# A change to a kernel

A Trainium2 kernel in raw Bass. Each change is traced through the code before it is run; then its result is given, and at the end why.

## The inputs

From the reference program:

~~~python
kernel_name = 'mk_vit_tower_postln_d1_tok_img256_r4_409163'
~~~

The reference program's inputs, by name, type and shape:

~~~text
x: float32 [8, 64, 128, 64]
L0_tok_W: float32 [64, 1152]
L0_ffn_router_w: float32 [8, 64]
L0_ffn_w1: float32 [8, 64, 64]
L0_ffn_b1: float32 [8, 64]
L0_ffn_w2: float32 [8, 64, 64]
L0_ffn_b2: float32 [8, 64]
~~~

## The kernel

This version passes the check below.

~~~python
import math
from contextlib import ExitStack
import numpy as np
import concourse.bass as bass
from concourse import mybir
F32 = mybir.dt.float32
F16 = mybir.dt.float16
BF16 = mybir.dt.bfloat16
ALU = mybir.AluOpType
ACT = mybir.ActivationFunctionType
AX = mybir.AxisListType
B, C, T, V = 8, 64, 128, 64
PATCH, STRIDE = 16, 8
NP = (T + STRIDE - PATCH) // STRIDE + 1
NM = T // STRIDE
NF = 2 * (PATCH // 2 + 1)
D = 64
E = 8
HALF = STRIDE // 2
BP = B // 2
NT = BP * NP
NTOK = 128 * NT
QC = 1024
NQ = NTOK // QC
PAIRS = NT // 2
LATE_SPLITS = {2: 5, 6: 6, 10: 7}
NPAIR = E // 2
G = 8
NG = NT // G
CH = 4
NCH = G // CH
WIDE = NPAIR * 128 + E + D
XR = 3
XLEN = NM * HALF * V
CONSTS = 128 + HALF * NF + E + D + 2 * G
def constants():
    c = np.zeros((128, CONSTS + NPAIR * 128), np.float32)
    c[:, 0:128] = np.eye(128)
    for half in range(2):
        for s in range(HALF):
            for f in range(PATCH // 2 + 1):
                a = 2 * math.pi * f * (HALF * half + s) / PATCH
                c[64 * half:64 * half + 64, 128 + NF * s + f] = math.cos(a) / math.sqrt(PATCH)
                c[64 * half:64 * half + 64, 128 + NF * s + NF // 2 + f] = -math.sin(a) / math.sqrt(PATCH)
    at = 128 + HALF * NF
    c[:, at:at + E] = np.arange(E) - E
    at += E
    for row in range(128):
        c[row, at + row % 64] = 1.0
    at += D
    c[:, at:at + G] = -0.5
    c[:, at + G:at + 2 * G] = math.e
    for e in range(E):
        for part in range(2):
            c[part * E + e, CONSTS + 64 * e:CONSTS + 64 * e + 64] = 1.0
    return c
def tower(nc, x, W, router_w, w1, b1, w2, b2, consts, out):
    ctx = ExitStack()
    with ctx:
        def sb(name, shape, dt):
            return ctx.enter_context(nc.sbuf_tensor(name, shape, dt))
        def sem(name):
            return ctx.enter_context(nc.semaphore(name))
        cst = sb("cst", [128, CONSTS], F32)
        ident = cst[:, 0:128]
        dft = cst[:, 128:128 + HALF * NF].rearrange("p (s g) -> p s g", s=HALF)
        at = 128 + HALF * NF
        enum = cst[:, at:at + E]
        at += E
        both = cst[:, at:at + D]
        minus_half = cst[:, at + D:at + D + G]
        euler = cst[:, at + D + G:at + D + 2 * G]
        ident16 = sb("ident16", [128, 128], F16)
        sel = sb("sel", [2 * E, NPAIR * 128], F16)
        weff = sb("weff", [128, HALF, 128], F32)
        xedge = sb("xedge", [128, B, V], F32)
        ring = sb("ring", [128, XR * XLEN], F32)
        xring = ring[:, :].rearrange("p (r m s v) -> p r m s v", r=XR, m=NM, s=HALF)
        probs = ring[:, 0:4 * QC].rearrange("p (i q) -> p i q", i=4)
        probs_lo = ring[:, 4 * QC:6 * QC].bitcast(F16).rearrange("p (i q) -> p i q", i=4)
        sums = sb("sums", [128, B * (NM + 1) * V], F32)
        prod = sums[:, :].rearrange("p (b m c v) -> p b m c v", b=BP, m=NM + 1, c=2)
        outT = sums[:, 0:NTOK]
        wres = sums[:, (NQ - 1) * QC:(NQ - 1) * QC + 2 * WIDE].rearrange("p (i k) -> p i k", i=2)
        big = sb("big", [128, 3 * NTOK // 2], F32)
        fT = [big[:, i * NTOK // 2:(i + 1) * NTOK // 2].bitcast(F16) for i in range(3)]
        h = sb("h", [128, NT, D], F32)
        f = sb("f", [128, NT, D], F32)
        wraw = f[0:D, 0:2 * NF, :].rearrange("o (g h) c -> o g h c", h=2)
        wdft = [h[:, NF * s:NF * s + NF, :] for s in range(3)] + [f[:, 2 * NF:3 * NF, :]]
        wpar = f[:, 3 * NF:3 * NF + 2 * HALF, :].rearrange("p (i s) o -> p i s o", i=2)
        fs = sb("fs", [128, NT, 2 * D], F16)
        sel_f = fs[0:2 * E, 0:2 * NPAIR * 128 // (2 * D), :].rearrange("p j o -> p (j o)").bitcast(F32)
        squares = sb("squares", [128, 2, G, D], F32)
        wpad = sb("wpad", [128, 128], F32)
        stat = sb("stat", [128, 8, NT], F32)
        rowsum = sb("rowsum", [128, NQ * NT], F32)
        rtmp = sb("rtmp", [128, 12, G * E], F32)
        rsmall = sb("rsmall", [128, 8, G], F32)
        wall = sb("wall", [128, WIDE], F32)
        wp = sb("wp", [128, 3, WIDE], BF16)
        w2s = sb("w2s", [128, NPAIR, D], F32)
        b1s = sb("b1s", [128, NPAIR], F32)
        hT = fT[0]
        combT = sb("combT", [2 * E, 2, G * 128], F16)
        late = ring[:, 0:15 * 512].rearrange("p (i t) -> p i t", t=512)
        hid, hidc, yT, att = late[:, 0:4], late[:, 4:8], late[:, 8:10], late[:, 10]
        sq_g, sq_h, sq_o = (late[:, 11 + i, :].rearrange("p (j o) -> p j o", o=D) for i in range(3))
        combine = late[:, 14, :].bitcast(F16)[:, 0:2 * G * 2 * E].rearrange("p (i j e) -> p i j e", i=2, e=2 * E)
        ps = ctx.enter_context(nc.psum_tensor("ps", [128, 4096], F32))
        def bank(i, n=1):
            return ps[:, 512 * i:512 * (i + n)]
        s_cst, s_self, s_wg, s_xe, s_w, s_w1r = (sem(n) for n in ("s_cst", "s_self", "s_wg", "s_xe", "s_w", "s_w1r"))
        s_xb = [sem(f"s_x{i}") for i in range(XR)]
        s_id16, s_zero, s_split, s_wp = (sem(n) for n in ("s_id16", "s_zero", "s_split", "s_wp"))
        s_wfold, s_weff, s_fold, s_sqf, s_wpad = (sem(n) for n in ("s_wfold", "s_weff", "s_fold", "s_sqf", "s_wpad"))
        s_prod, s_prodev, s_tr, s_h, s_pad, s_padev = (sem(n) for n in ("s_prod", "s_prodev", "s_tr", "s_h", "s_pad", "s_padev"))
        s_ss, s_rt, s_fs, s_ftr, s_ftev, s_ftev2 = (sem(n) for n in ("s_ss", "s_rt", "s_fs", "s_ftr", "s_ftev", "s_ftev2"))
        s_sc, s_pr, s_lo, s_pv, s_oev = (sem(n) for n in ("s_sc", "s_pr", "s_lo", "s_pv", "s_oev"))
        (s_at, s_att, s_g, s_gsq, s_ss1, s_rn, s_gn, s_res, s_mean, s_cen, s_hsq, s_var, s_rstd, s_ln, s_hhi, s_hs,
         s_htr, s_htev, s_lg, s_gap, s_route, s_centred, s_exp, s_comb, s_ctr, s_cev, s_up, s_gelu, s_ex, s_hc, s_dn, s_yev, s_y, s_z,
         s_mean2, s_cen2, s_osq, s_var2, s_rstd2, s_fin, s_out) = (sem(n) for n in (
             "s_at", "s_att", "s_g", "s_gsq", "s_ss1", "s_rn", "s_gn", "s_res", "s_mean", "s_cen", "s_hsq", "s_var",
             "s_rstd", "s_ln", "s_hhi", "s_hs", "s_htr", "s_htev", "s_lg", "s_gap", "s_route", "s_centred", "s_exp", "s_comb", "s_ctr",
             "s_cev", "s_up", "s_gelu", "s_ex", "s_hc", "s_dn", "s_yev", "s_y", "s_z", "s_mean2", "s_cen2", "s_osq",
             "s_var2", "s_rstd2", "s_fin", "s_out"))
        s_ch = [sem(f"s_ch{i}") for i in range(6)]
        block = ctx.enter_context(nc.Block())
        def chained(eng, s, base=0):
            n = [0]
            def then(ins):
                n[0] += 1
                ins.then_inc(s, 1)
                eng.wait_ge(s, base + n[0])
            return then
        x_h = x.rearrange("b c (m h s) v -> b h c m (s v)", m=NM, h=2)
        out_t = out.rearrange("(bp b2) (v n) o -> bp b2 v n o", b2=2, n=NP)
        @block.sync
        def _(sp):
            for half in range(2):
                sp.dma_start(wraw[:, :, half, :], W.rearrange("o (g c) -> o g c", c=C)).then_inc(s_wg, 16)
            for b in range(B):
                for half in range(2):
                    if b >= XR:
                        sp.wait_ge(s_prod, b - XR + 1)
                    sp.dma_start(xring[64 * half:64 * half + 64, b % XR, :, :, :].rearrange("p m s v -> p m (s v)"),
                                 x_h[b, half]).then_inc(s_xb[b % XR], 16)
            for g in range(NG):
                sp.wait_ge(s_fin, g + 1)
                n0 = g * G % NP
                for b2 in range(2):
                    sp.dma_start(out_t[g * G // NP, b2, :, n0:n0 + G, :],
                                 h[64 * b2:64 * b2 + 64, g * G:(g + 1) * G, :]).then_inc(s_out, 16)
            sp.wait_ge(s_out, 16 * 2 * NG)
        @block.gpsimd
        def _(pool):
            pool.memset(wall[:, :], 0.0).then_inc(s_zero, 1)
            pool.wait_ge(s_zero, 1)
            for half in range(2):
                rows = slice(64 * half, 64 * half + 64)
                pool.dma_start(xedge[rows], x[:, :, T - 1, :].rearrange("b c v -> c b v")).then_inc(s_xe, 16)
                pool.dma_start(wall[rows, 0:512].rearrange("p (e k) -> p e k", e=E),
                               w1.rearrange("e d k -> d e k")).then_inc(s_w, 16)
                with nc.allow_non_contiguous_dma(reason="512 floats"):
                    pool.dma_start(wall[rows, 512:512 + E], router_w.rearrange("e d -> d e")).then_inc(s_w, 16)
                pool.dma_start(wall[half * E:half * E + E, 512 + E:], b2).then_inc(s_w, 16)
                pool.dma_start(w2s[rows], w2[half:E:2].rearrange("i k o -> k i o")).then_inc(s_w1r, 16)
                with nc.allow_non_contiguous_dma(reason="512 floats"):
                    pool.dma_start(b1s[rows], b1[half:E:2].rearrange("i k -> k i")).then_inc(s_w1r, 16)
            pool.wait_ge(s_cst, 16)
            nc.gpsimd.tensor_copy(ident16[:, :], ident).then_inc(s_id16, 1)
            pool.wait_ge(s_self, 16)
            nc.gpsimd.tensor_copy(sel[:, :], sel_f).then_inc(s_id16, 1)
            gt = nc.gpsimd.tensor_tensor
            def sl(n):
                return slice(n * G, n * G + G)
            for i in range(NG):
                pool.wait_ge(s_ss, i + 1)
                gt(stat[:, 2, sl(i)], stat[:, 1, sl(i)], minus_half, ALU.pow).then_inc(s_rt, 1)
            pool.wait_ge(s_w, 96)
            then = chained(pool, s_split)
            then(nc.gpsimd.tensor_copy(wp[:, 0, :], wall[:, :]))
            then(gt(wres[:, 0, :], wall[:, :], wp[:, 0, :], ALU.subtract))
            then(nc.gpsimd.tensor_copy(wp[:, 1, :], wres[:, 0, :]))
            then(gt(wres[:, 1, :], wres[:, 0, :], wp[:, 1, :], ALU.subtract))
            nc.gpsimd.tensor_copy(wp[:, 2, :], wres[:, 1, :]).then_inc(s_wp, 1)
            def wide(v):
                return v.unsqueeze(2).to_broadcast([128, G, D])
            def rsqrt(dst, src, n):
                return gt(stat[:, dst, sl(n)], stat[:, src, sl(n)], minus_half, ALU.pow)
            def slot(g, s):
                x, y, q, z = g + 3, g + 2, g + 1, g - 1
                if 0 <= q < NG and s == 3:
                    pool.wait_ge(s_gap, q + 1)
                    gt(rsmall[:, 3, :], euler, rsmall[:, 2, :], ALU.pow).then_inc(s_exp, 1)
                if x < NG and s == 3:
                    pool.wait_ge(s_ss1, x + 1)
                    rsqrt(1, 0, x).then_inc(s_rn, 1)
                if x < NG and s == 5:
                    pool.wait_ge(s_gn, x + 1)
                    gt(h[:, sl(x), :], h[:, sl(x), :], f[:, sl(x), :], ALU.add).then_inc(s_res, 1)
                if x < NG and s == 7:
                    pool.wait_ge(s_mean, x + 1)
                    gt(h[:, sl(x), :], h[:, sl(x), :], wide(stat[:, 2, sl(x)]), ALU.subtract).then_inc(s_cen, 1)
                if 0 <= y < NG and s == 2:
                    pool.wait_ge(s_var, y + 1)
                    rsqrt(7, 3, y).then_inc(s_rstd, 1)
                if 0 <= y < NG and s == 4:
                    pool.wait_ge(s_hhi, y + 1)
                    gt(fs[:, sl(y), D:2 * D], h[:, sl(y), :], fs[:, sl(y), 0:D], ALU.subtract).then_inc(s_hs, 1)
                if 0 <= z < NG and s == 6:
                    pool.wait_ge(s_mean2, z + 1)
                    gt(h[:, sl(z), :], h[:, sl(z), :], wide(stat[:, 2, sl(z)]), ALU.subtract).then_inc(s_cen2, 1)
                if 1 <= z <= NG and s == 0:
                    pool.wait_ge(s_var2, z)
                    rsqrt(7, 3, z - 1).then_inc(s_rstd2, 1)
            for g in range(-3, NG + 3):
                for s in range(8):
                    slot(g, s)
        @block.tensor
        def _(pe):
            mm = nc.tensor.matmul
            pe.wait_ge(s_cst, 16)
            pe.wait_ge(s_wg, 32)
            for g in range(NF):
                last = mm(ps[:, D * g:D * g + D], wraw[:, g, :, :].rearrange("o h c -> o (h c)"), ident[0:D, 0:D],
                          is_transpose=True, start=True, stop=True)
            last.then_inc(s_wfold, 1)
            pe.wait_ge(s_weff, 1)
            def products(b):
                pe.wait_ge(s_xb[b % XR], 32 * (b // XR + 1))
                if b >= 2:
                    pe.wait_ge(s_prodev, b - 1)
                for q in range(2):
                    for s in range(HALF):
                        last = mm(bank(2 * (b % 2) + q).rearrange("p (m v) -> p m v", v=V), weff[:, s, :],
                                  xring[:, b % XR, 8 * q:8 * q + 8, s, :], start=(s == 0), stop=(s == HALF - 1))
                last.then_inc(s_prod, 1)
            def tokens(i):
                bp, n0 = i // 2, 8 * (i % 2)
                pe.wait_ge(s_prodev, 2 * bp + 2)
                pe.wait_ge(s_padev, 1)
                if i >= 1:
                    pe.wait_ge(s_h, i)
                for k in range(8):
                    for s in range(2):
                        last = mm(bank(4 + s)[:, 64 * k:64 * k + 64],
                                  prod[64 * s:64 * s + 64, bp, n0 + k + s, :, :].rearrange("p c v -> p (c v)"),
                                  ident[64 * s:64 * s + 64, 64 * s:64 * s + 64], is_transpose=True, start=True, stop=True)
                last.then_inc(s_tr, 1)
            def split_transposes(i):
                pe.wait_ge(s_fs, i + 1)
                for kind in range(3):
                    n = 3 * i + kind
                    if n >= 2:
                        before = n - 2
                        pe.wait_ge(*((s_ftev, before // 3 + 1) if before % 3 == 2 else
                                     (s_ftev2, 2 * (before // 3) + before % 3 + 1)))
                    dst = bank(6 + n % 2).bitcast(F16)
                    for k in range(8):
                        j = 8 * i + k
                        if kind == 0:
                            last = mm(dst[:, 128 * k:128 * k + 128], fs[:, j, :], ident16[:, :], is_transpose=True,
                                      start=True, stop=True)
                        else:
                            for rows in (0, 64):
                                last = mm(dst[rows:rows + 64, 128 * k:128 * k + 128],
                                          fs[:, j, 64 * (kind - 1):64 * kind], ident16[:, :], is_transpose=True,
                                          start=True, stop=True)
                    last.then_inc(s_ftr, 1)
            for b in range(B):
                products(b)
                if b == 1:
                    pe.wait_ge(s_xe, 32)
                    pe.wait_ge(s_wpad, 1)
                    mm(bank(7).rearrange("p (b v) -> p b v", v=V), wpad[:, :], xedge[:, :, :],
                       start=True, stop=True).then_inc(s_pad, 1)
                if b >= 2:
                    tokens(b - 2)
                if b >= 4:
                    if b == 4:
                        pe.wait_ge(s_id16, 2)
                    split_transposes(b - 4)
            tokens(B - 2)
            split_transposes(4)
            tokens(B - 1)
            def scores(k, q0):
                for half in range(2):
                    for i in (1, 2):
                        last = mm(bank(2 * (k % 2) + half), fT[0][:, 128 * k:128 * k + 128],
                                  fT[i][:, bass.ds(q0 + 512 * half, 512)], start=(i == 1), stop=(i == 2))
                last.then_inc(s_sc, 1)
            def weighted(t, first_probs):
                pe.wait_ge(s_pr, first_probs + 2 * t + 2)
                for e in range(2):
                    k = 2 * t + e
                    for half in range(2):
                        mm(bank(4 + half), fs[:, k, :],
                           probs[:, 2 * (t % 2) + e, :].bitcast(BF16)[:, 1024 * half + 1:1024 * half + 1024:2],
                           start=(k == 0), stop=False, skip_group_check=True)
                pe.wait_ge(s_lo, first_probs + 2 * t + 2)
                for half in range(2):
                    for e in range(2):
                        k = 2 * t + e
                        last = mm(bank(4 + half)[64 * e:64 * e + 64, :], fs[:, k, 0:64],
                                  probs_lo[:, 2 * (t % 2) + e, 512 * half:512 * half + 512],
                                  start=False, stop=(k >= NT - 2), skip_group_check=True)
                last.then_inc(s_pv, 1)
                return last
            pe.wait_ge(s_prodev, B)
            pe.wait_ge(s_ftev, 1)
            pe.wait_ge(s_ftev2, 2)
            scores(0, 0)
            scores(1, 0)
            def chunk(q, last_chunk):
                first = isinstance(q, int) and q == 0
                for t in range(PAIRS):
                    if first and t in LATE_SPLITS:
                        split_transposes(LATE_SPLITS[t])
                    if first and t % 4 == 3 and t < PAIRS - 1:
                        pe.wait_ge(s_ftev, (t + 1) // 4 + 1)
                        pe.wait_ge(s_ftev2, 2 * ((t + 1) // 4) + 2)
                    if first and t == 0:
                        pe.wait_ge(s_h, NG)
                    if t < PAIRS - 1 or not last_chunk:
                        nk, nq = (2 * t + 2, q * QC) if t < PAIRS - 1 else (0, (q + 1) * QC)
                        for e in range(2):
                            pe.wait_ge(s_pr, q * NT + 2 * t + 1 + e)
                            scores(nk + e, nq)
                    if t == 0 and not (isinstance(q, int) and q == 0):
                        pe.wait_ge(s_oev, q)
                    weighted(t, q * NT)
            chunk(0, False)
            with pe.Fori(1, NQ - 1) as q:
                chunk(q, False)
            chunk(NQ - 1, True)
            pe.wait_ge(s_oev, NQ)
            pe.wait_ge(s_wp, 1)
            pe.wait_ge(s_w1r, 64)
            def attention_tokens(x):
                if x >= 1:
                    pe.wait_ge(s_att, x)
                for k in range(G):
                    last = mm(bank(0)[:, D * k:D * k + D], outT[:, 128 * (G * x + k):128 * (G * x + k) + 128], both,
                              start=True, stop=True)
                last.then_inc(s_at, 1)
            def token_transposes(y):
                pe.wait_ge(s_hs, y + 1)
                if y >= 2:
                    pe.wait_ge(s_cev, y - 1)
                if y >= 1:
                    pe.wait_ge(s_centred, y)
                for k in range(G):
                    last = mm(bank(1).bitcast(F16)[:, 128 * k:128 * k + 128], fs[:, G * y + k, :], ident16[:, :],
                              is_transpose=True, start=True, stop=True)
                last.then_inc(s_htr, 1)
            def router_logits(y):
                pe.wait_ge(s_htev, y + 1)
                for k in range(G):
                    for part in range(3):
                        last = mm(bank(1)[:, E * k:E * k + E], hT[:, 128 * (G * y + k):128 * (G * y + k) + 128],
                                  wp[:, part, 512:512 + E], start=(part == 0), stop=(part == 2))
                last.then_inc(s_lg, 1)
            def combine_transposes(y):
                pe.wait_ge(s_comb, y + 1)
                pe.wait_ge(s_centred, min(y + 2, NG))
                for k in range(G):
                    last = mm(bank(1).bitcast(F16)[0:2 * E, 128 * k:128 * k + 128], combine[:, y % 2, k, :],
                              ident16[:, :], is_transpose=True, start=True, stop=True)
                last.then_inc(s_ctr, 1)
            def up(u):
                n, i = u // NPAIR, u % NPAIR
                if u >= 2:
                    pe.wait_ge(s_gelu, u - 1)
                for part in range(3):
                    last = mm(bank(2 + u % 2), wp[:, part, 128 * i:128 * i + 128], hT[:, 512 * n:512 * n + 512],
                              start=(part == 0), stop=(part == 2))
                last.then_inc(s_up, 1)
            def expand(u):
                n, i = u // NPAIR, u % NPAIR
                pe.wait_ge(s_cev, n // NCH + 1)
                if u >= 2:
                    pe.wait_ge(s_hc, u - 1)
                t0 = 512 * (n % NCH)
                mm(bank(4 + u % 2), sel[:, 128 * i:128 * i + 128], combT[:, n // NCH % 2, t0:t0 + 512],
                   start=True, stop=True).then_inc(s_ex, 1)
            def down(u):
                n, i = u // NPAIR, u % NPAIR
                if i == 0 and n >= 1:
                    pe.wait_ge(s_yev, n)
                pe.wait_ge(s_hc, u + 2)
                for e in range(2):
                    last = mm(bank(6)[64 * e:64 * e + 64, :], w2s[:, i + e, :], hidc[:, (u + e) % 4, :],
                              start=(i == 0), stop=(i == 2), skip_group_check=True)
                last.then_inc(s_dn, 1)
            def result(n):
                pe.wait_ge(s_yev, n + 1)
                if n >= 1:
                    pe.wait_ge(s_z, n)
                for k in range(CH):
                    dst = bank(7)[:, D * k:D * k + D]
                    mm(dst, yT[:, n % 2, 128 * k:128 * k + 128], both, start=True, stop=False)
                    t0 = 512 * (n % NCH) + 128 * k
                    for part in range(3):
                        last = mm(dst, combT[:, n // NCH % 2, t0:t0 + 128], wp[0:2 * E, part, 512 + E:],
                                  start=False, stop=(part == 2))
                last.then_inc(s_y, 1)
            for g in range(-3, NG + 1):
                for s in range(8):
                    u = 8 * g + s
                    if s == 0 and g + 3 < NG:
                        attention_tokens(g + 3)
                    if s == 0 and 0 <= g < NG:
                        combine_transposes(g)
                    if 0 <= u < 8 * NG:
                        up(u)
                    if 1 <= u <= 8 * NG:
                        expand(u - 1)
                    if u >= 4 and u % 2 == 0 and u - 4 < 8 * NG:
                        down(u - 4)
                    if u >= 7 and u % 4 == 3 and (u - 7) // 4 < 2 * NG:
                        result((u - 7) // 4)
                    if s == 5 and 0 <= g + 2 < NG:
                        token_transposes(g + 2)
                    if s == 6 and 0 <= g + 2 < NG:
                        router_logits(g + 2)
        @block.scalar
        def _(act):
            a = nc.scalar.activation
            act.dma_start(cst[:, :], consts[:, 0:CONSTS]).then_inc(s_cst, 16)
            act.dma_start(sel_f, consts[0:2 * E, CONSTS:]).then_inc(s_self, 16)
            def h_squares(i):
                act.wait_ge(s_h, i + 1)
                if i >= 2:
                    act.wait_ge(s_ss, i - 1)
                a(squares[:, i % 2], h[:, G * i:G * i + G, :], ACT.Square).then_inc(s_sqf, 1)
            def split_out(i):
                act.wait_ge(s_ftr, 3 * i + 3)
                a(fT[2][:, 1024 * i:1024 * i + 1024], bank(6 + (3 * i + 2) % 2).bitcast(F16),
                  ACT.Copy).then_inc(s_ftev, 1)
            for b in range(B):
                act.wait_ge(s_prod, b + 1)
                a(prod[:, b // 2, 0:NM, b % 2, :], bank(2 * (b % 2), 2).rearrange("p (m v) -> p m v", v=V),
                  ACT.Copy).then_inc(s_prodev, 1)
                if b == 1:
                    act.wait_ge(s_pad, 1)
                    a(prod[:, :, NM, :, :], bank(7).rearrange("p (b c v) -> p b c v", c=2, v=V),
                      ACT.Copy).then_inc(s_padev, 1)
                if b >= 2:
                    h_squares(b - 2)
                if b >= 4:
                    split_out(b - 4)
            h_squares(B - 2)
            split_out(4)
            h_squares(B - 1)
            def exps(q, first):
                for k in range(NT):
                    if first and k % 2 == 0 and k // 2 - 1 in LATE_SPLITS:
                        split_out(LATE_SPLITS[k // 2 - 1])
                    act.wait_ge(s_sc, q * NT + k + 1)
                    if not (first and k < 4):
                        act.wait_ge(s_pv, q * PAIRS + k // 2 - 1)
                    a(probs[:, k % 4, :], bank(2 * (k % 2), 2), ACT.Exp,
                      accum_out=rowsum[:, bass.ds(q * NT + k, 1)]).then_inc(s_pr, 1)
            exps(0, True)
            with act.Fori(1, NQ) as q:
                exps(q, False)
            def sl(n):
                return slice(n * G, n * G + G)
            for g in range(-3, NG + 2):
                for s in range(8):
                    u, x, y, z = 8 * g + s, g + 3, g + 2, g - 1
                    if s == 0 and 0 <= g < NG:
                        act.wait_ge(s_ctr, g + 1)
                        if g >= 2:
                            act.wait_ge(s_y, 2 * g - 2)
                        a(combT[:, g % 2, :], bank(1).bitcast(F16)[0:2 * E, :], ACT.Copy).then_inc(s_cev, 1)
                    if 0 <= u < 8 * NG:
                        act.wait_ge(s_up, u + 1)
                        if u >= 4:
                            act.wait_ge(s_hc, u - 3)
                        a(hid[:, u % 4, :], bank(2 + u % 2), ACT.Gelu, bias=b1s[:, u % 4:u % 4 + 1]).then_inc(s_gelu, 1)
                    if u >= 6 and u % 4 == 2 and (u - 6) // 4 < 2 * NG:
                        n = (u - 6) // 4
                        act.wait_ge(s_dn, 2 * n + 2)
                        if n >= 2:
                            act.wait_ge(s_y, n - 1)
                        a(yT[:, n % 2, :], bank(6), ACT.Copy).then_inc(s_yev, 1)
                    if s == 1 and x < NG:
                        act.wait_ge(s_g, x + 1)
                        a(sq_g, f[:, sl(x), :], ACT.Square).then_inc(s_gsq, 1)
                    if s == 0 and 0 <= y < NG:
                        act.wait_ge(s_cen, y + 1)
                        a(sq_h, h[:, sl(y), :], ACT.Square).then_inc(s_hsq, 1)
                    if s == 3 and 0 <= y < NG:
                        act.wait_ge(s_ln, y + 1)
                        a(fs[:, sl(y), 0:D], h[:, sl(y), :], ACT.Copy).then_inc(s_hhi, 1)
                    if s == 5 and 0 <= y < NG:
                        act.wait_ge(s_htr, y + 1)
                        a(hT[:, 1024 * y:1024 * y + 1024], bank(1).bitcast(F16), ACT.Copy).then_inc(s_htev, 1)
                    if s == 7 and z >= 0 and z < NG:
                        act.wait_ge(s_cen2, z + 1)
                        a(sq_o, h[:, sl(z), :], ACT.Square).then_inc(s_osq, 1)
        @block.vector
        def _(dve):
            tt, ts, cp, red = nc.vector.tensor_tensor, nc.vector.tensor_scalar, nc.vector.tensor_copy, nc.vector.tensor_reduce
            stt = nc.vector.scalar_tensor_tensor
            def wide(v, n, d=D):
                return v.unsqueeze(2).to_broadcast([128, n, d])
            dve.wait_ge(s_wfold, 1)
            raw = ps[:, 0:NF * D].rearrange("p (g o) -> p g o", o=D)
            for s in range(HALF):
                tt(wdft[s], raw, wide(dft[:, s, :], NF), ALU.mult).then_inc(s_fold, 1)
            for s in range(HALF):
                dve.wait_ge(s_fold, s + 1)
                by_f = wdft[s].rearrange("p (r f) o -> p o r f", r=2)
                for odd in range(2):
                    last = red(wpar[:, odd, s, :], by_f[:, :, :, odd::2], AX.XY, ALU.add)
            last.then_inc(s_fold, 1)
            dve.wait_ge(s_fold, HALF + 1)
            tt(weff[:, :, 0:D], wpar[:, 0], wpar[:, 1], ALU.add)
            tt(weff[:, :, D:2 * D], wpar[:, 0], wpar[:, 1], ALU.subtract).then_inc(s_weff, 1)
            dve.wait_ge(s_weff, 1)
            red(wpad[:, :], weff[:, :, :].rearrange("p s k -> p k s"), AX.X, ALU.add).then_inc(s_wpad, 1)
            then = chained(dve, s_ch[0])
            def tokens_out(i):
                dve.wait_ge(s_tr, i + 1)
                red(h[:, 8 * i:8 * i + 8, :], bank(4, 2).rearrange("p (s n o) -> p n o s", s=2, o=D),
                    AX.X, ALU.add).then_inc(s_h, 1)
            def norms(i):
                sl = slice(G * i, G * i + G)
                dve.wait_ge(s_sqf, i + 1)
                then(red(stat[:, 0, sl], squares[:, i % 2], AX.X, ALU.add))
                ts(stat[:, 1, sl], stat[:, 0, sl], 1e-24, None, ALU.max).then_inc(s_ss, 1)
            def normed(i):
                sl = slice(G * i, G * i + G)
                dve.wait_ge(s_rt, i + 1)
                then(tt(f[:, sl, :], h[:, sl, :], wide(stat[:, 2, sl], G), ALU.mult))
                then(cp(fs[:, sl, 0:D], f[:, sl, :]))
                tt(fs[:, sl, D:2 * D], f[:, sl, :], fs[:, sl, 0:D], ALU.subtract).then_inc(s_fs, 1)
            def splits_out(i):
                for kind in range(2):
                    n = 3 * i + kind
                    dve.wait_ge(s_ftr, n + 1)
                    cp(fT[kind][:, 1024 * i:1024 * i + 1024], bank(6 + n % 2).bitcast(F16)).then_inc(s_ftev2, 1)
            for b in range(2, B):
                tokens_out(b - 2)
                if b >= 4:
                    splits_out(b - 4)
                norms(b - 2)
                normed(b - 2)
            tokens_out(B - 2)
            splits_out(4)
            norms(B - 2)
            tokens_out(B - 1)
            normed(B - 2)
            norms(B - 1)
            normed(B - 1)
            def low_parts(q, first):
                for k in range(NT):
                    if first and k % 2 == 0 and k // 2 - 1 in LATE_SPLITS:
                        splits_out(LATE_SPLITS[k // 2 - 1])
                    dve.wait_ge(s_pr, q * NT + k + 1)
                    if not (first and k < 4):
                        dve.wait_ge(s_pv, q * PAIRS + k // 2 - 1)
                    tt(probs_lo[:, k % 4, :], probs[:, k % 4, :], probs[:, k % 4, :].bitcast(BF16)[:, 1:2 * QC:2],
                       ALU.subtract).then_inc(s_lo, 1)
                    if k == 0 and not first:
                        sums_out(q - 1)
            def sums_out(q):
                dve.wait_ge(s_pv, (q + 1) * PAIRS)
                cp(outT[:, bass.ds(q * QC, QC)], bank(4, 2)).then_inc(s_oev, 1)
            low_parts(0, True)
            with dve.Fori(1, NQ) as q:
                low_parts(q, False)
            dve.wait_ge(s_wp, 1)
            sums_out(NQ - 1)
            then = chained(dve, s_ch[1])
            dve.wait_ge(s_pr, NQ * NT)
            then(red(stat[:, 4, :], rowsum[:, :].rearrange("p (q k) -> p k q", q=NQ), AX.X, ALU.add))
            then(nc.vector.reciprocal(stat[:, 5, :], stat[:, 4, :]))
            then(ts(stat[:, 6, :], stat[:, 5, :], 1.0 - 0.8, None, ALU.mult))
            def sl(n):
                return slice(n * G, n * G + G)
            def attended(x):
                dve.wait_ge(s_at, x + 1)
                att_t = att.rearrange("p (j o) -> p j o", o=D)
                tt(att_t, bank(0).rearrange("p (j o) -> p j o", o=D), wide(stat[:, 6, sl(x)], G),
                   ALU.mult).then_inc(s_att, 1)
                dve.wait_ge(s_att, x + 1)
                stt(f[:, sl(x), :], f[:, sl(x), :], 0.8, att_t, ALU.mult, ALU.add).then_inc(s_g, 1)
            def attended_squares(x):
                dve.wait_ge(s_gsq, x + 1)
                then(red(stat[:, 5, sl(x)], sq_g, AX.X, ALU.add))
                ts(stat[:, 0, sl(x)], stat[:, 5, sl(x)], 1e-24, None, ALU.max).then_inc(s_ss1, 1)
            def attended_normed(x):
                dve.wait_ge(s_rn, x + 1)
                tt(f[:, sl(x), :], f[:, sl(x), :], wide(stat[:, 1, sl(x)], G), ALU.mult).then_inc(s_gn, 1)
            def mean(n, ready, done):
                dve.wait_ge(*ready)
                then(red(stat[:, 5, sl(n)], h[:, sl(n), :], AX.X, ALU.add))
                ts(stat[:, 2, sl(n)], stat[:, 5, sl(n)], 1.0 / D, None, ALU.mult).then_inc(done, 1)
            def variance(n, squares, ready, done):
                dve.wait_ge(*ready)
                then(red(stat[:, 5, sl(n)], squares, AX.X, ALU.add))
                ts(stat[:, 3, sl(n)], stat[:, 5, sl(n)], 1.0 / D, 1e-5, ALU.mult, ALU.add).then_inc(done, 1)
            def scaled(n, ready, done):
                dve.wait_ge(*ready)
                tt(h[:, sl(n), :], h[:, sl(n), :], wide(stat[:, 7, sl(n)], G), ALU.mult).then_inc(done, 1)
            def by_tile(v):
                return v.rearrange("p (t e) -> p t e", e=E)
            def R(i):
                return by_tile(rtmp[:, i, :])
            def of_tile(i):
                return wide(rsmall[:, i, :], G, E)
            numbers = enum.unsqueeze(1).to_broadcast([128, G, E])
            STEPS = 14
            def logits_out(y):
                dve.wait_ge(s_lg, y + 1)
                logits = by_tile(bank(1)[:, 0:G * E])
                then(red(rsmall[:, 0, :], logits, AX.X, ALU.max))
                tt(R(0), logits, of_tile(0), ALU.subtract).then_inc(s_centred, 1)
            def route(y, step):
                dve.wait_ge(s_centred, y + 1)
                if y or step:
                    dve.wait_ge(s_route, STEPS * y + step)
                if step == 0:
                    stt(R(2), R(0), 0.0, numbers, ALU.is_equal, ALU.mult).then_inc(s_route, 1)
                if step == 1:
                    red(rsmall[:, 1, :], R(2), AX.X, ALU.min).then_inc(s_route, 1)
                if step == 2:
                    tt(R(3), numbers, of_tile(1), ALU.is_equal).then_inc(s_route, 1)
                if step == 3:
                    stt(R(4), R(3), -1e30, R(0), ALU.mult, ALU.add).then_inc(s_route, 1)
                if step == 4:
                    red(rsmall[:, 2, :], R(4), AX.X, ALU.max).then_inc(s_gap, 1)
                    dve.wait_ge(s_gap, y + 1)
                    tt(R(5), R(4), of_tile(2), ALU.is_equal).then_inc(s_route, 1)
                if step == 5:
                    tt(R(6), R(5), numbers, ALU.mult).then_inc(s_route, 1)
                if step == 6:
                    red(rsmall[:, 4, :], R(6), AX.X, ALU.min).then_inc(s_route, 1)
                if step == 7:
                    tt(R(7), numbers, of_tile(4), ALU.is_equal).then_inc(s_route, 1)
                if step == 8:
                    dve.wait_ge(s_exp, y + 1)
                    ts(rsmall[:, 5, :], rsmall[:, 3, :], 1.0, None, ALU.add).then_inc(s_route, 1)
                if step == 9:
                    nc.vector.reciprocal(rsmall[:, 6, :], rsmall[:, 5, :]).then_inc(s_route, 1)
                if step == 10:
                    tt(R(8), R(7), of_tile(3), ALU.mult).then_inc(s_route, 1)
                if step == 11:
                    tt(R(9), R(8), R(3), ALU.add).then_inc(s_route, 1)
                if step == 12:
                    tt(R(10), R(9), of_tile(6), ALU.mult).then_inc(s_route, 1)
                if step == 13:
                    if y >= 2:
                        dve.wait_ge(s_ctr, y - 1)
                    cp(combine[:, y % 2, :, 0:E], R(10)).then_inc(s_route, 1)
                if step == 14:
                    tt(combine[:, y % 2, :, E:2 * E], R(10), combine[:, y % 2, :, 0:E], ALU.subtract).then_inc(s_comb, 1)
            def weigh(u):
                dve.wait_ge(s_gelu, u + 1)
                dve.wait_ge(s_ex, u + 1)
                if u >= 4:
                    dve.wait_ge(s_dn, u // 2 - 1)
                tt(hidc[:, u % 4, :], hid[:, u % 4, :], bank(4 + u % 2), ALU.mult).then_inc(s_hc, 1)
            def residual(n):
                dve.wait_ge(s_y, n + 1)
                t = slice(CH * n, CH * n + CH)
                stt(h[:, t, :], h[:, t, :], 2.0, bank(7)[:, 0:CH * D].rearrange("p (j o) -> p j o", o=D),
                    ALU.mult, ALU.add).then_inc(s_z, 1)
            for g in range(-3, NG + 3):
                for s in range(8):
                    u, x, y, q, z = 8 * g + s, g + 3, g + 2, g + 1, g - 1
                    if 0 <= q < NG:
                        route(q, 2 * s)
                    if 1 <= u <= 8 * NG:
                        weigh(u - 1)
                    if 0 <= q < NG and 2 * s + 1 <= STEPS:
                        route(q, 2 * s + 1)
                    if u >= 8 and u % 4 == 0 and (u - 8) // 4 < 2 * NG:
                        residual((u - 8) // 4)
                    if s == 0 and x < NG:
                        attended(x)
                    if s == 2 and x < NG:
                        attended_squares(x)
                    if s == 4 and x < NG:
                        attended_normed(x)
                    if s == 6 and x < NG:
                        mean(x, (s_res, x + 1), s_mean)
                    if s == 1 and 0 <= y < NG:
                        variance(y, sq_h, (s_hsq, y + 1), s_var)
                    if s == 3 and 0 <= y < NG:
                        scaled(y, (s_rstd, y + 1), s_ln)
                    if s == 5 and 0 <= z < NG:
                        mean(z, (s_z, 2 * z + 2), s_mean2)
                    if s == 7 and 0 <= z < NG:
                        variance(z, sq_o, (s_osq, z + 1), s_var2)
                    if s == 1 and 0 <= z - 1 < NG:
                        scaled(z - 1, (s_rstd2, z), s_fin)
                    if s == 7 and 0 <= y < NG:
                        logits_out(y)
_INS = ["x", "L0_tok_W", "L0_ffn_router_w", "L0_ffn_w1", "L0_ffn_b1", "L0_ffn_w2", "L0_ffn_b2"]
def kernel(**inputs):
    import numpy as _np
    import concourse.bacc as _bacc
    from concourse import mybir as _mybir
    from concourse.bass_utils import run_bass_kernel_spmd as _run
    nc = _bacc.Bacc("TRN2", target_bir_lowering=False, num_devices=1)
    arrays, args = {}, []
    for name in _INS:
        a = _np.ascontiguousarray(inputs[name])
        arrays[f"in_{name}_dram"] = a
        args.append(nc.dram_tensor(f"in_{name}_dram", a.shape, _mybir.dt.from_np(a.dtype), kind="ExternalInput").ap())
    c = constants()
    arrays["consts_dram"] = c
    args.append(nc.dram_tensor("consts_dram", c.shape, _mybir.dt.from_np(c.dtype), kind="ExternalInput").ap())
    args.append(nc.dram_tensor("out_dram", (B, V * NP, D), _mybir.dt.float32, kind="ExternalOutput").ap())
    tower(nc, *args)
    r = _run(nc, [arrays], core_ids=[0])
    return r.results[0]["out_dram"]
~~~

## The check

Each version is built for the chip and then run in the instruction-level simulator with its race detector on. The run must end, and the outputs must be finite and agree with the reference within bounds. A version can fail by a data race, a semaphore race, a deadlock, NaN or inf, wrong values, a read of memory that it has not written, or a refusal by the build. The simulator fills memory that was never written with NaN and refuses most reads of bytes that still belong to an earlier tile.

## Change 1, to the kernel above

~~~diff
--- before.py
+++ after.py
@@ -23,6 +23,7 @@
 QC = 1024
 NQ = NTOK // QC
 PAIRS = NT // 2
+EARLY = 3
 LATE_SPLITS = {2: 5, 6: 6, 10: 7}
 NPAIR = E // 2
 G = 8
@@ -118,10 +119,10 @@
         s_ss, s_rt, s_fs, s_ftr, s_ftev, s_ftev2 = (sem(n) for n in ("s_ss", "s_rt", "s_fs", "s_ftr", "s_ftev", "s_ftev2"))
         s_sc, s_pr, s_lo, s_pv, s_oev = (sem(n) for n in ("s_sc", "s_pr", "s_lo", "s_pv", "s_oev"))
         (s_at, s_att, s_g, s_gsq, s_ss1, s_rn, s_gn, s_res, s_mean, s_cen, s_hsq, s_var, s_rstd, s_ln, s_hhi, s_hs,
-         s_htr, s_htev, s_lg, s_gap, s_route, s_centred, s_exp, s_comb, s_ctr, s_cev, s_up, s_gelu, s_ex, s_hc, s_dn, s_yev, s_y, s_z,
+         s_htr, s_htev, s_lg, s_gap, s_route, s_rt_g, s_rt_h, s_cen_v, s_hs_v, s_centred, s_exp, s_comb, s_ctr, s_cev, s_up, s_gelu, s_ex, s_hc, s_dn, s_yev, s_y, s_z,
          s_mean2, s_cen2, s_osq, s_var2, s_rstd2, s_fin, s_out) = (sem(n) for n in (
              "s_at", "s_att", "s_g", "s_gsq", "s_ss1", "s_rn", "s_gn", "s_res", "s_mean", "s_cen", "s_hsq", "s_var",
-             "s_rstd", "s_ln", "s_hhi", "s_hs", "s_htr", "s_htev", "s_lg", "s_gap", "s_route", "s_centred", "s_exp", "s_comb", "s_ctr",
+             "s_rstd", "s_ln", "s_hhi", "s_hs", "s_htr", "s_htev", "s_lg", "s_gap", "s_route", "s_rt_g", "s_rt_h", "s_cen_v", "s_hs_v", "s_centred", "s_exp", "s_comb", "s_ctr",
              "s_cev", "s_up", "s_gelu", "s_ex", "s_hc", "s_dn", "s_yev", "s_y", "s_z", "s_mean2", "s_cen2", "s_osq",
              "s_var2", "s_rstd2", "s_fin", "s_out"))
         s_ch = [sem(f"s_ch{i}") for i in range(6)]
@@ -188,35 +189,36 @@
                 return v.unsqueeze(2).to_broadcast([128, G, D])
             def rsqrt(dst, src, n):
                 return gt(stat[:, dst, sl(n)], stat[:, src, sl(n)], minus_half, ALU.pow)
-            def slot(g, s):
-                x, y, q, z = g + 3, g + 2, g + 1, g - 1
-                if 0 <= q < NG and s == 3:
-                    pool.wait_ge(s_gap, q + 1)
-                    gt(rsmall[:, 3, :], euler, rsmall[:, 2, :], ALU.pow).then_inc(s_exp, 1)
-                if x < NG and s == 3:
+            def exponential(q):
+                pool.wait_ge(s_gap, q + 1)
+                gt(rsmall[:, 3, :], euler, rsmall[:, 2, :], ALU.pow).then_inc(s_exp, 1)
+            exponential(0)
+            def elementwise(x, y, q, z):
+                if y < NG:
+                    pool.wait_ge(s_mean, y + 1)
+                    gt(h[:, sl(y), :], h[:, sl(y), :], wide(stat[:, 2, sl(y)]), ALU.subtract).then_inc(s_cen, 1)
+                if z >= 1:
+                    pool.wait_ge(s_var2, z)
+                    rsqrt(7, 3, z - 1).then_inc(s_rstd2, 1)
+                if x < NG:
                     pool.wait_ge(s_ss1, x + 1)
                     rsqrt(1, 0, x).then_inc(s_rn, 1)
-                if x < NG and s == 5:
-                    pool.wait_ge(s_gn, x + 1)
-                    gt(h[:, sl(x), :], h[:, sl(x), :], f[:, sl(x), :], ALU.add).then_inc(s_res, 1)
-                if x < NG and s == 7:
-                    pool.wait_ge(s_mean, x + 1)
-                    gt(h[:, sl(x), :], h[:, sl(x), :], wide(stat[:, 2, sl(x)]), ALU.subtract).then_inc(s_cen, 1)
-                if 0 <= y < NG and s == 2:
+                if y < NG:
                     pool.wait_ge(s_var, y + 1)
                     rsqrt(7, 3, y).then_inc(s_rstd, 1)
-                if 0 <= y < NG and s == 4:
+                if q < NG:
+                    exponential(q)
+                if y < NG:
                     pool.wait_ge(s_hhi, y + 1)
                     gt(fs[:, sl(y), D:2 * D], h[:, sl(y), :], fs[:, sl(y), 0:D], ALU.subtract).then_inc(s_hs, 1)
-                if 0 <= z < NG and s == 6:
+                if x < NG:
+                    pool.wait_ge(s_gn, x + 1 - EARLY)
+                    gt(h[:, sl(x), :], h[:, sl(x), :], f[:, sl(x), :], ALU.add).then_inc(s_res, 1)
+                if 0 <= z < NG:
                     pool.wait_ge(s_mean2, z + 1)
                     gt(h[:, sl(z), :], h[:, sl(z), :], wide(stat[:, 2, sl(z)]), ALU.subtract).then_inc(s_cen2, 1)
-                if 1 <= z <= NG and s == 0:
-                    pool.wait_ge(s_var2, z)
-                    rsqrt(7, 3, z - 1).then_inc(s_rstd2, 1)
-            for g in range(-3, NG + 3):
-                for s in range(8):
-                    slot(g, s)
+            for g in range(0, NG + 2):
+                elementwise(g + 3, g + 2, g + 1, g - 1)
         @block.tensor
         def _(pe):
             mm = nc.tensor.matmul
@@ -345,17 +347,19 @@
                               start=True, stop=True)
                 last.then_inc(s_at, 1)
             def token_transposes(y):
-                pe.wait_ge(s_hs, y + 1)
+                pe.wait_ge(*((s_hs_v, y + 1) if y < EARLY - 1 else (s_hs, y + 2 - EARLY)))
+                if y >= 1:
+                    pe.wait_ge(s_centred, y)
                 if y >= 2:
                     pe.wait_ge(s_cev, y - 1)
-                if y >= 1:
-                    pe.wait_ge(s_centred, y)
                 for k in range(G):
                     last = mm(bank(1).bitcast(F16)[:, 128 * k:128 * k + 128], fs[:, G * y + k, :], ident16[:, :],
                               is_transpose=True, start=True, stop=True)
                 last.then_inc(s_htr, 1)
             def router_logits(y):
                 pe.wait_ge(s_htev, y + 1)
+                if y >= 1:
+                    pe.wait_ge(s_cev, y)
                 for k in range(G):
                     for part in range(3):
                         last = mm(bank(1)[:, E * k:E * k + E], hT[:, 128 * (G * y + k):128 * (G * y + k) + 128],
@@ -363,7 +367,7 @@
                 last.then_inc(s_lg, 1)
             def combine_transposes(y):
                 pe.wait_ge(s_comb, y + 1)
-                pe.wait_ge(s_centred, min(y + 2, NG))
+                pe.wait_ge(s_htev, min(y + 2, NG))
                 for k in range(G):
                     last = mm(bank(1).bitcast(F16)[0:2 * E, 128 * k:128 * k + 128], combine[:, y % 2, k, :],
                               ident16[:, :], is_transpose=True, start=True, stop=True)
@@ -420,10 +424,10 @@
                         down(u - 4)
                     if u >= 7 and u % 4 == 3 and (u - 7) // 4 < 2 * NG:
                         result((u - 7) // 4)
-                    if s == 5 and 0 <= g + 2 < NG:
+                    if s == 7 and 0 <= g + 2 < NG:
                         token_transposes(g + 2)
-                    if s == 6 and 0 <= g + 2 < NG:
-                        router_logits(g + 2)
+                    if s == 0 and 0 <= g + 1 < NG:
+                        router_logits(g + 1)
         @block.scalar
         def _(act):
             a = nc.scalar.activation
@@ -489,18 +493,24 @@
                     if s == 1 and x < NG:
                         act.wait_ge(s_g, x + 1)
                         a(sq_g, f[:, sl(x), :], ACT.Square).then_inc(s_gsq, 1)
-                    if s == 0 and 0 <= y < NG:
-                        act.wait_ge(s_cen, y + 1)
+                    if s == 3 and x < NG and g < 0:
+                        act.wait_ge(s_ss1, x + 1)
+                        a(stat[:, 5, sl(x)], stat[:, 0, sl(x)], ACT.Sqrt).then_inc(s_rt_g, 1)
+                    if s == 1 and 0 <= y < NG:
+                        act.wait_ge(*((s_cen_v, y + 1) if g < 0 else (s_cen, y + 2 - EARLY)))
                         a(sq_h, h[:, sl(y), :], ACT.Square).then_inc(s_hsq, 1)
-                    if s == 3 and 0 <= y < NG:
+                    if s == 3 and 0 <= y < NG and g < 0:
+                        act.wait_ge(s_var, y + 1)
+                        a(stat[:, 4, sl(y)], stat[:, 3, sl(y)], ACT.Sqrt).then_inc(s_rt_h, 1)
+                    if s == 5 and 0 <= y < NG:
                         act.wait_ge(s_ln, y + 1)
                         a(fs[:, sl(y), 0:D], h[:, sl(y), :], ACT.Copy).then_inc(s_hhi, 1)
-                    if s == 5 and 0 <= y < NG:
+                    if s == 7 and 0 <= y < NG:
                         act.wait_ge(s_htr, y + 1)
                         a(hT[:, 1024 * y:1024 * y + 1024], bank(1).bitcast(F16), ACT.Copy).then_inc(s_htev, 1)
-                    if s == 7 and z >= 0 and z < NG:
-                        act.wait_ge(s_cen2, z + 1)
-                        a(sq_o, h[:, sl(z), :], ACT.Square).then_inc(s_osq, 1)
+                    if s == 0 and 0 <= z - 1 < NG:
+                        act.wait_ge(s_cen2, z)
+                        a(sq_o, h[:, sl(z - 1), :], ACT.Square).then_inc(s_osq, 1)
         @block.vector
         def _(dve):
             tt, ts, cp, red = nc.vector.tensor_tensor, nc.vector.tensor_scalar, nc.vector.tensor_copy, nc.vector.tensor_reduce
@@ -594,10 +604,17 @@
                 then(red(stat[:, 5, sl(x)], sq_g, AX.X, ALU.add))
                 ts(stat[:, 0, sl(x)], stat[:, 5, sl(x)], 1e-24, None, ALU.max).then_inc(s_ss1, 1)
             def attended_normed(x):
-                dve.wait_ge(s_rn, x + 1)
-                tt(f[:, sl(x), :], f[:, sl(x), :], wide(stat[:, 1, sl(x)], G), ALU.mult).then_inc(s_gn, 1)
+                if x < EARLY:
+                    dve.wait_ge(s_rt_g, x + 1)
+                    then(nc.vector.reciprocal(stat[:, 1, sl(x)], stat[:, 5, sl(x)]))
+                    then(tt(f[:, sl(x), :], f[:, sl(x), :], wide(stat[:, 1, sl(x)], G), ALU.mult))
+                    then(tt(h[:, sl(x), :], h[:, sl(x), :], f[:, sl(x), :], ALU.add))
+                else:
+                    dve.wait_ge(s_rn, x + 1 - EARLY)
+                    tt(f[:, sl(x), :], f[:, sl(x), :], wide(stat[:, 1, sl(x)], G), ALU.mult).then_inc(s_gn, 1)
             def mean(n, ready, done):
-                dve.wait_ge(*ready)
+                if ready:
+                    dve.wait_ge(*ready)
                 then(red(stat[:, 5, sl(n)], h[:, sl(n), :], AX.X, ALU.add))
                 ts(stat[:, 2, sl(n)], stat[:, 5, sl(n)], 1.0 / D, None, ALU.mult).then_inc(done, 1)
             def variance(n, squares, ready, done):
@@ -606,6 +623,8 @@
                 ts(stat[:, 3, sl(n)], stat[:, 5, sl(n)], 1.0 / D, 1e-5, ALU.mult, ALU.add).then_inc(done, 1)
             def scaled(n, ready, done):
                 dve.wait_ge(*ready)
+                if done is s_ln and n < EARLY - 1:
+                    then(nc.vector.reciprocal(stat[:, 7, sl(n)], stat[:, 4, sl(n)]))
                 tt(h[:, sl(n), :], h[:, sl(n), :], wide(stat[:, 7, sl(n)], G), ALU.mult).then_inc(done, 1)
             def by_tile(v):
                 return v.rearrange("p (t e) -> p t e", e=E)
@@ -670,37 +689,50 @@
                 t = slice(CH * n, CH * n + CH)
                 stt(h[:, t, :], h[:, t, :], 2.0, bank(7)[:, 0:CH * D].rearrange("p (j o) -> p j o", o=D),
                     ALU.mult, ALU.add).then_inc(s_z, 1)
+            STEPS_OF = {1: (0,), 2: (1, 2), 3: (3, 4), 4: (5, 6), 5: (7, 8, 9), 6: (10, 11), 7: (12, 13, 14)}
             for g in range(-3, NG + 3):
                 for s in range(8):
                     u, x, y, q, z = 8 * g + s, g + 3, g + 2, g + 1, g - 1
-                    if 0 <= q < NG:
-                        route(q, 2 * s)
+                    steps = STEPS_OF.get(s, ()) if 0 <= q < NG else ()
+                    for step in steps[0:1]:
+                        if step:
+                            route(q, step)
                     if 1 <= u <= 8 * NG:
                         weigh(u - 1)
-                    if 0 <= q < NG and 2 * s + 1 <= STEPS:
-                        route(q, 2 * s + 1)
+                    if s == 1 and 0 <= q < NG:
+                        logits_out(q)
+                    for step in steps[1:2]:
+                        route(q, step)
                     if u >= 8 and u % 4 == 0 and (u - 8) // 4 < 2 * NG:
                         residual((u - 8) // 4)
+                    if s == 0 and 0 <= y < NG and g < 0:
+                        dve.wait_ge(s_mean, y + 1)
+                        tt(h[:, sl(y), :], h[:, sl(y), :], wide(stat[:, 2, sl(y)], G), ALU.subtract).then_inc(s_cen_v, 1)
                     if s == 0 and x < NG:
                         attended(x)
+                    if s == 0 and 1 <= z <= NG:
+                        variance(z - 1, sq_o, (s_osq, z), s_var2)
                     if s == 2 and x < NG:
                         attended_squares(x)
+                    if s == 2 and 0 <= y < NG:
+                        variance(y, sq_h, (s_hsq, y + 1), s_var)
                     if s == 4 and x < NG:
                         attended_normed(x)
-                    if s == 6 and x < NG:
-                        mean(x, (s_res, x + 1), s_mean)
-                    if s == 1 and 0 <= y < NG:
-                        variance(y, sq_h, (s_hsq, y + 1), s_var)
-                    if s == 3 and 0 <= y < NG:
-                        scaled(y, (s_rstd, y + 1), s_ln)
+                    if s == 4 and 0 <= y < NG:
+                        scaled(y, (s_rt_h, y + 1) if g < 0 else (s_rstd, y + 2 - EARLY), s_ln)
+                    if s == 6 and 0 <= y < NG and g < 0:
+                        dve.wait_ge(s_hhi, y + 1)
+                        tt(fs[:, sl(y), D:2 * D], h[:, sl(y), :], fs[:, sl(y), 0:D], ALU.subtract).then_inc(s_hs_v, 1)
+                    if s == 7 and x < NG:
+                        mean(x, (s_res, x + 1 - EARLY) if g >= 0 else None, s_mean)
                     if s == 5 and 0 <= z < NG:
                         mean(z, (s_z, 2 * z + 2), s_mean2)
-                    if s == 7 and 0 <= z < NG:
-                        variance(z, sq_o, (s_osq, z + 1), s_var2)
-                    if s == 1 and 0 <= z - 1 < NG:
+                    if s == 2 and 0 <= z - 1 < NG:
                         scaled(z - 1, (s_rstd2, z), s_fin)
-                    if s == 7 and 0 <= y < NG:
-                        logits_out(y)
+                    for step in steps[2:]:
+                        route(q, step)
+                    if s == 1 and 0 <= q < NG:
+                        route(q, 0)
 _INS = ["x", "L0_tok_W", "L0_ffn_router_w", "L0_ffn_w1", "L0_ffn_b1", "L0_ffn_w2", "L0_ffn_b2"]
 def kernel(**inputs):
     import numpy as _np
~~~

### Trace

1. The hunks in order.
- `EARLY = 3` and four new semaphores `s_rt_g, s_rt_h, s_cen_v, s_hs_v`, listed in the same place in both tuples.
- Pool: `slot` becomes `exponential(0)` plus `elementwise(g+3, g+2, g+1, g-1)` for g = 0..9. It touches stat rows 1, 2, 3, 7, h, fs and rsmall 2 and 3.
- PE: waits of `token_transposes` (TT), `router_logits` (RL) and `combine_transposes` (CT) on bank 1. TT moves to s = 7, RL to s = 0 of the next g.
- ACT: early Sqrt into stat 5 and stat 4. The `sq_h`, hi-part, hT and `sq_o` steps move.
- DVE: early groups normalised, centred and split there. `STEPS_OF` reschedules routing, and logits, variances and `scaled` move.

2. Sizes: NP = 16, NT = 64, NG = 8, NQ = 8. DVE takes x = 0..2 and y = 0, 1 (g < 0); Pool takes x ≥ 3 and y ≥ 2.

3. Shifted counts. Pool's first trip (x=3, y=2, q=1, z=-1) raises `s_cen`, `s_rn`, `s_rstd`, `s_hs` and `s_res` to 1.
- ACT at y = 2 waits `s_cen, y + 2 - EARLY` = 1.
- DVE waits `s_rn` 1, `s_rstd` 1 and `s_res` 1.
- TT(2) waits `s_hs` 1; Pool waits `s_gn` 1, raised only in DVE's `else` branch, first for x = 3.
- `s_mean`, `s_var`, `s_hhi` and `s_ss1` are raised for every group, so their unshifted counts stand. `s_gap` is raised for every q, and `exponential(0)` takes the first. All counts agree.

4. Bank 1. Does a writer overtake a reader? PE order is TT(y) at g=y-2, s=7, then CT(y-1), then RL(y) in the next s=0.
- CT(y-1) waits `s_htev, min(y + 1, NG)` in terms of this y, so TT(y) has been copied out.
- RL(y) waits `s_htev` y+1 and `s_cev` y, so CT(y-1) has been copied out.
- TT(y+1) waits `s_centred` y+1, raised by the last logits read; the earlier max read was waited on by `then`.
First trips: TT(0), RL(0), TT(1), CT(0) with `s_htev` 2, RL(1) with `s_cev` 1. Last: CT(7) waits `s_htev` 8, and RL(7) ran at g = 6. The Trainium skill's PSUM page makes any two engines in one bank and quadrant a collision; these waits exclude it. Transposes overwrite, and RL opens with start on part 0, so no accumulation is lost.

5. Early DVE data, group 0.
- g=-3: `attended_squares` finishes stat 0 and raises `s_ss1`. ACT waits for it and writes Sqrt into stat 5. DVE waits `s_rt_g`, takes the reciprocal into stat 1, scales f, adds to h, each through `then`. `mean` with `None` therefore reads finished h, and its later write of stat 5 follows the reciprocal's read.
- g=-2, s=0: DVE waits `s_mean` 1 and subtracts, raising `s_cen_v`. ACT squares at s=1, `variance` waits `s_hsq`, ACT writes Sqrt of stat 3 into stat 4 after `s_var`, and `scaled` waits `s_rt_h`, then uses `then(nc.vector.reciprocal(...))` for stat 7. Its h read follows the subtract through `s_cen_v`, `s_hsq`.
- s=5 writes fs hi after `s_ln`; DVE at s=6 waits `s_hhi`, which also orders its own `scaled` write. TT(0) waits `s_hs_v` 1.
The Vector page warns that the drain does not protect a same-engine read after a write; a semaphore stands in each case here.

6. Is stat 4 still live? Its first use, the rowsum total, ends in a `then` reciprocal before `attended` begins. The Sqrt sees a variance plus 1e-5, or at least 1e-24: no NaN. Operands are SBUF float32, legal for ACT. Sqrt error is small beside the tolerance to be expected; `Rsqrt`, which the ScalarE page discourages, is absent.

7. Scratch reuse.
- `sq_h`: ACT for y waits the centring, which follows `mean(y)` at g=y-3, s=7, after variance(y-1) at s=2. Early: cen_v(y) is issued after that variance, whose reduction was waited on.
- `sq_o`: osq(k) waits `s_cen2` k+1, from mean2(k) at DVE g=k+1, s=5. variance2(k-1) ran at that g, s=0.
- `sq_g`: gated by `s_g`, issued after the preceding reduction.
- rsmall 3: `exponential(q+1)` waits the next `s_gap`, after steps 8 and 10 in the `s_route` chain.
All close.

8. Routing. `steps[0:1]` skips step 0, which runs at the end of s=1 after `logits_out(q)`. Steps 1..14 then follow in order: s=5 gives 7, 8, 9 and s=7 gives 12, 13, 14. Thus `s_route, STEPS * y + step` is met in order and gains 14 per group. R(0) is rewritten only after all prior steps.

9. Deadlock, a middle trip g.
- Pool starts with `s_mean` g+3 (DVE, g-1, s=7), then `s_var2` g-1. That needs DVE variance(g-2) at s=0, which needs `s_osq` g-1: ACT s=0 after gelu(8g), with cen2(g-2) from Pool's preceding trip. PE issues `up(8g)` before RL, so gelu(8g) can run.
- CT(g) needs `s_comb` g+1 (DVE g-1, s=7) and `s_htev` g+2 (ACT g-1, s=7). That follows TT(g+1), needing Pool's hs of trip g-1, which comes before its res and mean2.
- Then `s_ss1` and `s_var` come from DVE s=2, with `s_gap` from s=3. DVE s=2 also waits `s_rstd2` g-1, already issued by Pool. Step 8 at s=5 waits `s_exp`, which depends on nothing later than s=3.
- `s_hhi` follows `s_ln` of s=4. res follows `s_gn` of s=4 and precedes the mean2 wait, so mean(x) at s=7 is reached.
- mean2(g-1) at s=5 needs `s_z` 2g: residual at s=4, result at PE s=3, yT at ACT s=2, down at s=2, weigh(8g-1) at s=0. No cycle.

10. Opening: Pool's `exponential(0)` waits route step 4 at g=-1, s=3. That needs RL(0) at g=-1, s=0, whose `s_htev` 1 comes from ACT at g=-2; nothing in g<0 waits on Pool except step 8 of q=0, which `exponential(0)` serves first.

11. Tail: osq for z-1=7 runs at ACT g=9 (`range(-3, NG + 2)` includes it); Pool's rstd2 for group 7 runs at z=8, g=9; DVE `scaled(7)` at g=9, s=2. `s_fin` reaches 8 and the stores finish.

12. Weighing. No fault was found. The riskiest new access is RL(y) writing bank 1 after CT(y-1), closed by `pe.wait_ge(s_cev, y)`; next is Pool's late start, closed by the `EARLY` offsets of step 3. The residual risk lies in an overlooked ordering. The forecast is a pass.

Verdict before the run: it passes the check (chance of passing: 90 in 100).

### Result

The version passed the check.

## Why change 1 passed

A near version failed with a data race:

~~~text
PsumBankConflict: PSUM bank conflict (core 0): PE WRITE(ps) and the earlier Activation READ(ps) both use PSUM bank 1, partitions 0-31, and nothing orders them: the earlier instruction is Activation instruction #553 and engine PE is only synchronized with Activation instructions through #552.
Prior Instruction I-5194 : ACT Activation wait:S[s_htr]>=2 out=[dt.float16@big_set+1024:[[24576, 128], [1, 1024]]] in=[dt.float16@ps_set+1024:[[8192, 128], [1, 1024]], 0, 1, 0] func=ActivationFunctionType.Copy  update:S[s_htev]++1
[cut]
~~~

From that version to this one:

~~~diff
--- before.py
+++ after.py
@@ -368,4 +368,5 @@
             def combine_transposes(y):
                 pe.wait_ge(s_comb, y + 1)
+                pe.wait_ge(s_htev, min(y + 2, NG))
                 for k in range(G):
                     last = mm(bank(1).bitcast(F16)[0:2 * E, 128 * k:128 * k + 128], combine[:, y % 2, k, :],
~~~

Bank 1 is shared in turn by token transposes, router logits and combine transposes. In the new order PE issues `token_transposes(y+1)` at s = 7, then `combine_transposes(y)` and `router_logits(y+1)` at the next s = 0. So the combine write comes while ACT may still be copying the token transposes to hT.

The line that keeps this right is `pe.wait_ge(s_htev, min(y + 2, NG))`. The near version differs by that line alone and had only `pe.wait_ge(s_comb, y + 1)`, which speaks of group y's routing, not of the copy of group y+1. Its message fits: the ACT Copy waits `s_htr` >= 2, writes at +1024 and increments `s_htev`, so it is the copy of group 1. The PE instruction is cut; it is likely `combine_transposes(0)`, since `router_logits(1)` waits for `s_htev` 2.

The original kernel ran `router_logits(y+1)` earlier, and its combine wait `s_centred, min(y + 2, NG)` implied the copy. Kept in the new order, that wait would need logits issued later on PE (not run).

The rule comes from the PSUM page and the message: two engines must not use one bank and quadrant unordered, whatever the columns.

On a chip. No chip run of this version is shown, and a pass in the simulator leaves that open.

The trace in hindsight. Step 4 decided it: "CT(y-1) waits `s_htev, min(y + 1, NG)` in terms of this y" is the line the near version lacks, and its first trip, CT(0) with `s_htev` 2, is the copy in the message. Step 12 instead ranks `pe.wait_ge(s_cev, y)` as riskiest; the near run shows the `s_htev` wait to be one that breaks when missing. Step 1's "stat rows 1, 2, 3, 7" for Pool leaves out row 0, read by `rsqrt(1, 0, x)`, and the same list leaves out `f`, read by the add that raises `s_res`; nothing rests on either. The counts in steps 2 to 11 hold on recounting. The pass settles, for the simulator, the deadlock walk of step 9 and the Sqrt accuracy that step 6 took as "small beside the tolerance to be expected", a guess, as no bound is printed.

To carry over. When a reschedule moves a PE write into a shared PSUM bank ahead of another PE step whose semaphore used to cover an earlier reader, check that the moved write is still ordered after that reader, here by a wait on that reader's own completion semaphore.
